# Attention operand loads split by head pairs with their own semaphores, and a later start for the next group's row-max work in the turn schedule

A Trainium2 kernel in raw Bass, reviewed for correctness before it was run.

## The reference

~~~python
import numpy as np
import jax
import jax.numpy as jnp
def _softmax(x, axis=-1):
    return jax.nn.softmax(x, axis=axis)
def _gelu(x):
    return jax.nn.gelu(x, approximate=True)
def _silu(x):
    return jax.nn.silu(x)
def _sigmoid(x):
    return jax.nn.sigmoid(x)
def _layernorm(x, axis=-1, eps=1e-05):
    m = jnp.mean(x, axis=axis, keepdims=True)
    v = jnp.var(x, axis=axis, keepdims=True)
    return (x - m) / jnp.sqrt(v + eps)
def _scatter_add(tgt, idx, src, axis=0):
    return tgt.at[idx].add(src)
def _segment_sum(src, seg, n):
    return jax.ops.segment_sum(src, seg, n)
kernel_name = 'mk_recurrent_d2_jaxref_r8_7bb7ac'
def setup_inputs(seed: int=0):
    np.random.seed(seed)
    _w = jnp.asarray
    def _L0_attn_setup():
        import jax, jax.numpy as jnp
        import numpy as np
        ROPE_THETA = 10000.0
        N_HEAD = 16
        def _rope(x, theta):
            T, D = (x.shape[-2], x.shape[-1])
            pos = jnp.arange(T, dtype=jnp.float32)
            inv_freq = 1.0 / theta ** (jnp.arange(0, D, 2, dtype=jnp.float32) / D)
            freqs = pos[:, None] * inv_freq[None, :]
            cos = jnp.cos(freqs).astype(x.dtype)[None, None]
            sin = jnp.sin(freqs).astype(x.dtype)[None, None]
            x_even = x[..., ::2]
            x_odd = x[..., 1::2]
            rot = jnp.stack((x_even * cos - x_odd * sin, x_even * sin + x_odd * cos), axis=-1)
            return rot.reshape(x.shape)
        key = jax.random.key(seed)
        ks = jax.random.split(key, 5)
        B, T, E = (4, 256, 128)
        s = 0.02
        return {'x': jax.random.normal(ks[0], (B, T, E), jnp.float32), 'Wqkv': jax.random.normal(ks[1], (E, 3 * E), jnp.float32) * s, 'bqkv': jax.random.normal(ks[2], (3 * E,), jnp.float32) * s, 'Wproj': jax.random.normal(ks[3], (E, E), jnp.float32) * s, 'bproj': jax.random.normal(ks[4], (E,), jnp.float32) * s}
    _L0_attn_in = _L0_attn_setup()
    def _L0_ffn_setup():
        import jax, jax.numpy as jnp
        import numpy as np
        B, SEQ, DIM = (2, 512, 128)
        E, S = (8, 64)
        HID = 4 * DIM
        SCALE = DIM ** 0.5
        def rmsnorm(x, gamma):
            n = jnp.linalg.norm(x, axis=-1, keepdims=True)
            return x / jnp.maximum(n, 1e-12) * SCALE * gamma
        key = jax.random.key(seed)
        ks = jax.random.split(key, 4)
        w_init = lambda k, shape: jax.random.normal(k, shape, dtype=jnp.float32) * 0.02
        return {'x': jax.random.normal(ks[0], (B, SEQ, DIM), dtype=jnp.float32), 'norm_gamma': jnp.ones((DIM,), jnp.float32), 'slot_norm_gamma': jnp.ones((DIM,), jnp.float32), 'slot_embeds': jax.random.normal(ks[1], (E, S, DIM), dtype=jnp.float32), 'w1': w_init(ks[2], (E, DIM, HID)), 'b1': jnp.zeros((E, HID), jnp.float32), 'w2': w_init(ks[3], (E, HID, DIM)), 'b2': jnp.zeros((E, DIM), jnp.float32)}
    _L0_ffn_in = _L0_ffn_setup()
    def _L1_attn_setup():
        import jax, jax.numpy as jnp
        import numpy as np
        B, T, D, H = (2, 256, 128, 16)
        Dh = D // H
        def _rope(q, k):
            t = q.shape[2]
            dh = q.shape[3]
            inv_freq = 1.0 / 10000.0 ** (jnp.arange(0, dh, 2, dtype=jnp.float32) / dh)
            pos = jnp.arange(t, dtype=jnp.float32)
            freqs = pos[:, None] * inv_freq[None, :]
            sin = jnp.sin(freqs)[None, None]
            cos = jnp.cos(freqs)[None, None]
            def rot(x):
                xe, xo = (x[..., ::2], x[..., 1::2])
                re = xe * cos - xo * sin
                ro = xe * sin + xo * cos
                return jnp.stack([re, ro], axis=-1).reshape(x.shape)
            return (rot(q), rot(k))
        key = jax.random.key(seed)
        k1, k2, k3 = jax.random.split(key, 3)
        s = 1.0 / np.sqrt(D)
        return {'x': jax.random.normal(k1, (B, T, D), dtype=jnp.float32), 'w_qkv': jax.random.normal(k2, (3 * D, D), dtype=jnp.float32) * s, 'b_qkv': jnp.zeros((3 * D,), dtype=jnp.float32), 'w_out': jax.random.normal(k3, (D, D), dtype=jnp.float32) * s, 'b_out': jnp.zeros((D,), dtype=jnp.float32)}
    _L1_attn_in = _L1_attn_setup()
    def _L1_ffn_setup():
        import jax, jax.numpy as jnp
        import numpy as np
        N_EXPERTS = 16
        TOPK = 2
        CAPACITY_FACTOR = 1.0
        EPS_GATE = 1e-06
        LN_EPS = 1e-05
        key = jax.random.key(seed)
        ks = jax.random.split(key, 8)
        B, S, D, F, E = (4, 256, 128, 512, N_EXPERTS)
        Fp = F // E
        s = 0.02
        return {'x': jax.random.normal(ks[0], (B, S, D), dtype=jnp.float32), 'wg': s * jax.random.normal(ks[1], (D, E), dtype=jnp.float32), 'bg': jnp.zeros((E,), dtype=jnp.float32), 'w1': s * jax.random.normal(ks[2], (E, D, Fp), dtype=jnp.float32), 'b1': jnp.zeros((E, Fp), dtype=jnp.float32), 'w2': s * jax.random.normal(ks[3], (E, Fp, D), dtype=jnp.float32), 'b2': jnp.zeros((E, D), dtype=jnp.float32), 'gamma': jnp.ones((D,), dtype=jnp.float32), 'beta': jnp.zeros((D,), dtype=jnp.float32)}
    _L1_ffn_in = _L1_ffn_setup()
    _d = {'L0_attn_x': _L0_attn_in['x'], 'L0_attn_Wqkv': _L0_attn_in['Wqkv'], 'L0_attn_bqkv': _L0_attn_in['bqkv'], 'L0_attn_Wproj': _L0_attn_in['Wproj'], 'L0_attn_bproj': _L0_attn_in['bproj'], 'L0_ffn_norm_gamma': _L0_ffn_in['norm_gamma'], 'L0_ffn_slot_norm_gamma': _L0_ffn_in['slot_norm_gamma'], 'L0_ffn_slot_embeds': _L0_ffn_in['slot_embeds'], 'L0_ffn_w1': _L0_ffn_in['w1'], 'L0_ffn_b1': _L0_ffn_in['b1'], 'L0_ffn_w2': _L0_ffn_in['w2'], 'L0_ffn_b2': _L0_ffn_in['b2'], 'L1_attn_w_qkv': _L1_attn_in['w_qkv'], 'L1_attn_b_qkv': _L1_attn_in['b_qkv'], 'L1_attn_w_out': _L1_attn_in['w_out'], 'L1_attn_b_out': _L1_attn_in['b_out'], 'L1_ffn_wg': _L1_ffn_in['wg'], 'L1_ffn_bg': _L1_ffn_in['bg'], 'L1_ffn_w1': _L1_ffn_in['w1'], 'L1_ffn_b1': _L1_ffn_in['b1'], 'L1_ffn_w2': _L1_ffn_in['w2'], 'L1_ffn_b2': _L1_ffn_in['b2'], 'L1_ffn_gamma': _L1_ffn_in['gamma'], 'L1_ffn_beta': _L1_ffn_in['beta']}
    _x0 = _d['L0_attn_x']
    _d['L0_attn_x'] = jax.random.normal(jax.random.fold_in(jax.random.key(seed), 1), (2, 1024, 128), dtype=_x0.dtype)
    del _x0
    return _d
def reference(L0_attn_x, L0_attn_Wqkv, L0_attn_bqkv, L0_attn_Wproj, L0_attn_bproj, L0_ffn_norm_gamma, L0_ffn_slot_norm_gamma, L0_ffn_slot_embeds, L0_ffn_w1, L0_ffn_b1, L0_ffn_w2, L0_ffn_b2, L1_attn_w_qkv, L1_attn_b_qkv, L1_attn_w_out, L1_attn_b_out, L1_ffn_wg, L1_ffn_bg, L1_ffn_w1, L1_ffn_b1, L1_ffn_w2, L1_ffn_b2, L1_ffn_gamma, L1_ffn_beta):
    def _L0_attn_ref(x, Wqkv, bqkv, Wproj, bproj):
        import jax, jax.numpy as jnp
        import numpy as np
        ROPE_THETA = 10000.0
        N_HEAD = 16
        def _rope(x, theta):
            T, D = (x.shape[-2], x.shape[-1])
            pos = jnp.arange(T, dtype=jnp.float32)
            inv_freq = 1.0 / theta ** (jnp.arange(0, D, 2, dtype=jnp.float32) / D)
            freqs = pos[:, None] * inv_freq[None, :]
            cos = jnp.cos(freqs).astype(x.dtype)[None, None]
            sin = jnp.sin(freqs).astype(x.dtype)[None, None]
            x_even = x[..., ::2]
            x_odd = x[..., 1::2]
            rot = jnp.stack((x_even * cos - x_odd * sin, x_even * sin + x_odd * cos), axis=-1)
            return rot.reshape(x.shape)
        B, T, E = x.shape
        H = N_HEAD
        D = E // H
        qkv = x @ Wqkv + bqkv
        q, k, v = jnp.split(qkv, 3, axis=-1)
        q = q.reshape(B, T, H, D).transpose(0, 2, 1, 3)
        k = k.reshape(B, T, H, D).transpose(0, 2, 1, 3)
        v = v.reshape(B, T, H, D).transpose(0, 2, 1, 3)
        q = _rope(q, ROPE_THETA)
        k = _rope(k, ROPE_THETA)
        scores = jnp.einsum('bhqd,bhkd->bhqk', q, k) * D ** (-0.5)
        causal = jnp.tril(jnp.ones((T, T), dtype=bool))
        scores = jnp.where(causal[None, None], scores, -jnp.inf)
        weights = jax.nn.softmax(scores, axis=-1)
        out = jnp.einsum('bhqk,bhkd->bhqd', weights, v)
        out = out.transpose(0, 2, 1, 3).reshape(B, T, E)
        return out @ Wproj + bproj
    def _L0_ffn_ref(x, norm_gamma, slot_norm_gamma, slot_embeds, w1, b1, w2, b2):
        import jax, jax.numpy as jnp
        import numpy as np
        B, SEQ, DIM = (2, 512, 128)
        E, S = (8, 64)
        HID = 4 * DIM
        SCALE = DIM ** 0.5
        def rmsnorm(x, gamma):
            n = jnp.linalg.norm(x, axis=-1, keepdims=True)
            return x / jnp.maximum(n, 1e-12) * SCALE * gamma
        xn = rmsnorm(x, norm_gamma)
        sn = rmsnorm(slot_embeds, slot_norm_gamma)
        logits = jnp.einsum('bnd,esd->bnes', xn, sn)
        dispatch = jax.nn.softmax(logits, axis=1)
        b, n, e, s = logits.shape
        combine = jax.nn.softmax(logits.reshape(b, n, e * s), axis=-1)
        slots = jnp.einsum('bnd,bnes->besd', xn, dispatch)
        h = jnp.einsum('besd,edh->besh', slots, w1) + b1[None, :, None, :]
        h = jax.nn.gelu(h, approximate=False)
        eo = jnp.einsum('besh,ehd->besd', h, w2) + b2[None, :, None, :]
        eo = eo.reshape(b, e * s, DIM)
        out = jnp.einsum('bmd,bnm->bnd', eo, combine)
        return out
    def _L1_attn_ref(x, w_qkv, b_qkv, w_out, b_out):
        import jax, jax.numpy as jnp
        import numpy as np
        B, T, D, H = (2, 256, 128, 16)
        Dh = D // H
        def _rope(q, k):
            t = q.shape[2]
            dh = q.shape[3]
            inv_freq = 1.0 / 10000.0 ** (jnp.arange(0, dh, 2, dtype=jnp.float32) / dh)
            pos = jnp.arange(t, dtype=jnp.float32)
            freqs = pos[:, None] * inv_freq[None, :]
            sin = jnp.sin(freqs)[None, None]
            cos = jnp.cos(freqs)[None, None]
            def rot(x):
                xe, xo = (x[..., ::2], x[..., 1::2])
                re = xe * cos - xo * sin
                ro = xe * sin + xo * cos
                return jnp.stack([re, ro], axis=-1).reshape(x.shape)
            return (rot(q), rot(k))
        b, t, d = x.shape
        qkv = x @ w_qkv.T + b_qkv
        q, k, v = jnp.split(qkv, 3, axis=-1)
        q = q.reshape(b, t, H, Dh).transpose(0, 2, 1, 3)
        k = k.reshape(b, t, H, Dh).transpose(0, 2, 1, 3)
        v = v.reshape(b, t, H, Dh).transpose(0, 2, 1, 3)
        q, k = _rope(q, k)
        scores = jnp.einsum('bhtd,bhsd->bhts', q, k) / jnp.sqrt(jnp.float32(Dh))
        causal = jnp.tril(jnp.ones((t, t), dtype=bool))[None, None]
        scores = jnp.where(causal, scores, -jnp.inf)
        probs = jax.nn.softmax(scores, axis=-1)
        out = jnp.einsum('bhts,bhsd->bhtd', probs, v)
        out = out.transpose(0, 2, 1, 3).reshape(b, t, d)
        return out @ w_out.T + b_out
    def _L1_ffn_ref(x, wg, bg, w1, b1, w2, b2, gamma, beta):
        import jax, jax.numpy as jnp
        import numpy as np
        N_EXPERTS = 16
        TOPK = 2
        CAPACITY_FACTOR = 1.0
        EPS_GATE = 1e-06
        LN_EPS = 1e-05
        B, S, D = x.shape
        E = wg.shape[1]
        capacity = int(CAPACITY_FACTOR * B)
        scores = jax.nn.softmax(x @ wg + bg, axis=-1)
        _, top_i = jax.lax.top_k(scores, TOPK)
        mask = jax.nn.one_hot(top_i, E, dtype=scores.dtype).sum(-2)
        masked = scores * mask
        denom = masked.sum(0, keepdims=True) + EPS_GATE
        route = masked / denom * capacity
        route_e = jnp.transpose(route, (2, 0, 1))
        max_len = S // 2
        _, seq_ids = jax.lax.top_k(route_e, max_len)
        seq_ids = jnp.sort(seq_ids, axis=-1)
        b_idx = jnp.arange(B)[None, :, None]
        xg = x[b_idx, seq_ids]
        h = jnp.einsum('ebld,edf->eblf', xg, w1) + b1[:, None, None, :]
        h = jax.nn.gelu(h, approximate=False)
        out = jnp.einsum('eblf,efd->ebld', h, w2) + b2[:, None, None, :]
        outs = jnp.zeros_like(x).at[b_idx, seq_ids].add(out)
        z = x + outs
        mu = z.mean(-1, keepdims=True)
        var = ((z - mu) ** 2).mean(-1, keepdims=True)
        return (z - mu) / jnp.sqrt(var + LN_EPS) * gamma + beta
    x = L0_attn_x
    xn = _layernorm(x, axis=-1)
    s = _L0_attn_ref(xn, L0_attn_Wqkv, L0_attn_bqkv, L0_attn_Wproj, L0_attn_bproj)
    g = _silu(_L0_ffn_ref(xn, L0_ffn_norm_gamma, L0_ffn_slot_norm_gamma, L0_ffn_slot_embeds, L0_ffn_w1, L0_ffn_b1, L0_ffn_w2, L0_ffn_b2))
    x = x + s * g
    xn = _layernorm(x, axis=-1)
    s = _L1_attn_ref(xn, L1_attn_w_qkv, L1_attn_b_qkv, L1_attn_w_out, L1_attn_b_out)
    g = _silu(_L1_ffn_ref(xn, L1_ffn_wg, L1_ffn_bg, L1_ffn_w1, L1_ffn_b1, L1_ffn_w2, L1_ffn_b2, L1_ffn_gamma, L1_ffn_beta))
    x = x + s * g
    return x
_drawn_inputs = setup_inputs
def setup_inputs(seed=0):
    import zlib
    import numpy as np
    out = dict(_drawn_inputs(seed))
    spreads = {'L0_ffn_norm_gamma': (1.0, 0.6),
     'L0_ffn_slot_norm_gamma': (1.0, 0.6),
     'L0_ffn_b1': (0.0, 0.8),
     'L0_ffn_b2': (0.0, 0.8),
     'L1_attn_b_qkv': (0.0, 0.8),
     'L1_attn_b_out': (0.0, 0.8),
     'L1_ffn_bg': (0.0, 1.836),
     'L1_ffn_b1': (0.0, 2.0),
     'L1_ffn_b2': (0.0, 2.0),
     'L1_ffn_gamma': (1.0, 0.6),
     'L1_ffn_beta': (0.0, 2.0)}
    factors = {'L0_attn_Wqkv': 8.0,
     'L0_attn_bqkv': 8.0,
     'L0_attn_Wproj': 8.0,
     'L0_attn_bproj': 8.0,
     'L0_ffn_slot_embeds': 8.0,
     'L0_ffn_w1': 8.0,
     'L0_ffn_w2': 8.0,
     'L1_ffn_w1': 24.609,
     'L1_ffn_w2': 19.399,
     'L1_attn_w_qkv': 3.207,
     'L1_ffn_wg': 5.668}
    for name, (base, spread) in spreads.items():
        noise = np.random.default_rng([zlib.crc32(name.encode()), seed]).standard_normal(out[name].shape)
        drawn = base * np.exp(spread * noise) if base else spread * noise
        out[name] = jnp.asarray(drawn.astype(out[name].dtype))
    for name, factor in factors.items():
        out[name] = (out[name] * factor).astype(out[name].dtype)
    return out
~~~

## The kernel before

This version passed the check below.

Parts that the change does not touch are left out, as marked.

~~~python
from contextlib import ExitStack
import concourse.bass as bass
import numpy as np
from concourse import mybir
F32 = mybir.dt.float32
BF16 = mybir.dt.bfloat16
I32 = mybir.dt.int32
ALU = mybir.AluOpType
ACT = mybir.ActivationFunctionType
AX = mybir.AxisListType
P = 128
B, T, E = 2, 1024, 128
NT = B * T // P
TB = T // P
H, D = 16, 8
HG = 4
GB = H // HG
NG = B * GB
SCALE = float(D) ** -0.5
TERMS = 9
KR = TERMS * D
KM = KR + 2
VC = D + 1
VP = 32
NEG = -1.0e30
BANK = 512
LN_EPS = 1e-5
ROOT = float(E) ** 0.5
NE0, SL0, HID0 = 8, 64, 512
NB0 = NE0 * SL0 // P
HC0 = HID0 // P
NE1, F1 = 16, 32
FC1 = NE1 * F1 // P
CAP = T // 2
QC = 4
QW = T // QC
BITS = 30
STEPS = [
    [(0, 0, 0)],
    [(1, 128, 0), (7, 896, 896)],
    [(2, 256, 0), (6, 768, 768)],
    [(3, 384, 0), (5, 640, 640)],
    [(4, 512, 0)],
]
WIDTH = [1024, 1024, 1024, 1024, 512]
MAX_COST = 40
FEED = 600
SLOT = [0, 1, 0, 1, 2]
NX = len(STEPS) * HG
MAXES = [
    ([(0, 0, 128), (4, 512, 128)], 0),
    ([(1, 0, 256), (5, 512, 256)], 1),
    ([(2, 0, 384)], 2),
    ([(6, 512, 384)], 10),
    ([(3, 0, 512)], 3),
    ([(4, 0, 512)], 4),
    ([(5, 0, 512)], 5),
    ([(6, 0, 512)], 6),
    ([(7, 0, 512)], 7),
    ([(7, 512, 512)], 11),
]
NM = len(MAXES) * HG
MT = NM + 1
def pv_rows(step):
    rows = []
    for j, q0, col in STEPS[step]:
        if q0 < BANK:
            rows.append((j, q0, BANK - q0, col))
            rows.append((j, BANK, BANK, col + BANK - q0))
        else:
            rows.append((j, q0, T - q0, col))
    return rows
def turn_order(has_prev, has_this, has_next):
    work = []
    for n in range(NX):
        s, h = divmod(n, HG)
        if has_this:
            work.append((("exp", n), WIDTH[s] + P))
        if s == 0 and h == 1 and has_prev:
            work.append((("pv", 1, len(STEPS) - 1, 0), 2 * BANK))
        if s == 0 and h == 3 and has_prev:
            work.append((("out",), 2 * BANK))
        if s >= 1 and has_this:
            rows = len(pv_rows(s - 1))
            for k, (_, _, w, _) in enumerate(pv_rows(s - 1)):
                if h == HG - min(rows, HG - 1) + k:
                    work.append((("pv", 0, s - 1, k), 4 * w))
    order, m, done, given = [], 0, 0, 0
    work.append((None, 0))
    for item, columns in work:
        while has_next and m < NM and (given <= done + FEED or item is None):
            width = sum(w for _, _, w in MAXES[m % len(MAXES)][0])
            order.append(("max", m))
            m, given, done = m + 1, given + width * MAX_COST // 16 + 150, done + width + P
            if m == NM:
                late = len(order)
        if item is not None:
            order.append(item)
            done += columns
    if has_next:
        order.insert(min(len(order), late + 3), ("shift",))
    return order
class Group:
    def __init__(self, g, r, nth):
        self.g, self.r, self.nth = g, r, nth
    def next(self):
        return Group(self.g + 1, 1 - self.r, self.nth + self.r)
def all_turns(eng, turn):
    turn(Group(-1, 1, 0), False, False, True)
    turn(Group(0, 0, 1), False, True, True)
    with eng.Fori(0, NG // 2 - 1) as it:
        turn(Group(it * 2 + 1, 1, it + 1), True, True, True)
        turn(Group(it * 2 + 2, 0, it + 2), True, True, True)
    turn(Group(NG - 1, 1, NG // 2), True, True, False)
    turn(Group(NG, 0, NG // 2 + 1), True, False, False)
class Chain:
    def __init__(self, eng, sem):
        self.eng, self.sem, self.n = eng, sem, 0
    def link(self, ins):
        self.n += 1
        ins.then_inc(self.sem, 1)
        self.eng.wait_ge(self.sem, self.n)
def wait(eng, sem, value):
    if not isinstance(value, int) or value > 0:
        eng.wait_ge(sem, value)
class Named:
    pass
def block_kernel(nc, a, out):
    ctx = ExitStack()
    with ctx:
        def sb(name, shape, dt=F32):
            return ctx.enter_context(nc.sbuf_tensor(name, shape, dt))
        def sem(name):
            return ctx.enter_context(nc.semaphore(name))
        q_dram = [nc.dram_tensor(f"q_thirds{n}", [3, B * E, T], BF16, kind="Internal").ap() for n in range(2)]
        k_dram = [nc.dram_tensor(f"k_thirds{n}", [3, B * E, T], BF16, kind="Internal").ap() for n in range(2)]
        x = sb("x", [P, NT, E])
        xn = sb("xn", [P, NT, E])
        xnT = sb("xnT", [P, NT * P])
        rot = sb("rot", [P, 2, T])
        ident = sb("ident", [P, P])
        identb = sb("identb", [P, P], BF16)
        maskq = sb("maskq", [P, P], BF16)
        maskk = sb("maskk", [P, P], BF16)
        gate = sb("gate", [P, NT, E])
        small = sb("small", [P, 16, 16])
        mv = sb("mv", [P, NT, 2])
        bnst = sb("bnst", [P, NT, 6])
        wqk = sb("wqk", [P, 4, E])
# ... lines 150 to 163 left out
        R3 = sb("R3", [P, 4608])
        qop = R1[:, 0:4096].bitcast(BF16).rearrange("p (r h t) -> p r h t", r=2, h=HG)
        kop = R1[:, 4096:8192].bitcast(BF16).rearrange("p (r h t) -> p r h t", r=2, h=HG)
        probs = [R2[:, 0:4096].rearrange("p (h t) -> p h t", h=HG),
                 R2[:, 4096:8192].rearrange("p (h t) -> p h t", h=HG),
# ... lines 169 to 184 left out
        hidT = R3[:, 0:1024].rearrange("p (r c n) -> p r c n", r=2, c=HC0)
        eo = disp.rearrange("p r i c -> p (r i c)")[:, 0:1024].rearrange("p (b k d) -> p b k d", b=B, k=NB0)
        semb = R3[:, 3072:3584].rearrange("p (k d) -> p k d", k=NB0)
        semT = R3[:, 3584:4096]
        b2b = R3[:, 4096:4608].rearrange("p (k d) -> p k d", k=NB0)
        gam0 = sb("gam0", [P, 2, E])
        b1c = sb("b1c", [P, NE0, HC0])
        rhid = R2[:, 0:8192].rearrange("p (f t) -> p f t", f=FC1)
        z = R2[:, 8192:10240].rearrange("p (t e) -> p t e", t=NT)
        route = R2[:, 10240:10496].rearrange("p (i b e) -> p i b e", i=TB, b=B)
        sc = [R2[:, 10496 + 256 * n:10752 + 256 * n].rearrange("p (t e) -> p t e", t=NT) for n in range(6)]
        rows = R2[:, 12288:12544]
        hit = R2[:, 12544:12800]
        greater = R2[:, 12800:13056]
        equal = R2[:, 13056:13312]
        prefix = R2[:, 13312:13568]
        nought = R2[:, 13568:13824]
        taken = R2[:, 13824:14080]
        takenb = R2[:, 14080:14208].bitcast(BF16)
        rw1 = R3[:, 0:512]
        rw2 = R3[:, 512:1024].rearrange("p (f d) -> p f d", f=FC1)
        rb2 = R2[:, 14336:15360].rearrange("p (q b d) -> p q b d", q=QC, b=B)
        gam1 = R3[:, 1280:1408]
        bet1 = R3[:, 1408:1536]
        blocksum = R3[:, 1536:1664]
        before = R3[:, 1664:1792]
        bgb = R3[:, 1792:1808]
        wg = R3[:, 1808:1824]
        rb1 = R3[:, 1824:1828]
        rank = R3[:, 1832:1848].rearrange("p (o e) -> p o e", o=1)
        spread = R3[:, 2048:4096].bitcast(BF16).rearrange("p (q b f c) -> p q b f c", q=QC, b=B, f=FC1)
        word = sb("word", [P, 4], I32)
        fbit = sb("fbit", [P, 1])
        count = sb("count", [P, 2])
        need = sb("need", [P, 1])
        ps = ctx.enter_context(nc.psum_tensor("ps", [P, 8, BANK], F32))
        flat = ps[:, :, :].rearrange("p n c -> p (n c)")
        def bank(n):
            return ps[:, n, :]
        def quarter(n, k):
            return ps[:, n, P * k:P * k + P]
        S = []
        for L in range(2):
            s = Named()
            s.weights = sem(f"weights{L}")
            s.ffn_weights = sem(f"ffn_weights{L}")
            s.variance = sem(f"variance{L}")
            s.deviation = sem(f"deviation{L}")
            s.xn = sem(f"xn{L}")
            s.xn_tr = sem(f"xn_tr{L}")
            s.xnT = sem(f"xnT{L}")
            s.v_ps = sem(f"v_ps{L}")
            s.v = sem(f"v{L}")
            s.qk_ps = sem(f"qk_ps{L}")
            s.roped = sem(f"roped{L}")
            s.summed = sem(f"summed{L}")
            s.high = sem(f"high{L}")
            s.less_high = sem(f"less_high{L}")
            s.middle = sem(f"middle{L}")
            s.low = sem(f"low{L}")
            s.stored = [sem(f"stored{L}_{r}") for r in range(2)]
            s.loaded = [sem(f"loaded{L}_{r}") for r in range(2)]
            s.shifted = [sem(f"shifted{L}_{r}") for r in range(2)]
            s.kop_ones = sem(f"kop_ones{L}")
            s.vgrp = sem(f"vgrp{L}")
            s.max_ps = sem(f"max_ps{L}")
            s.max_read = sem(f"max_read{L}")
            s.max_own = sem(f"max_own{L}")
            s.shift = sem(f"shift{L}")
            s.shift_tr = sem(f"shift_tr{L}")
            s.shift_read = sem(f"shift_read{L}")
            s.exp_ps = sem(f"exp_ps{L}")
            s.exp = sem(f"exp{L}")
            s.pv = sem(f"pv{L}")
            s.outT = sem(f"outT{L}")
            s.out_tr = sem(f"out_tr{L}")
            s.out_own = sem(f"out_own{L}")
            s.att = sem(f"att{L}")
            s.att_tr = sem(f"att_tr{L}")
            s.attT = sem(f"attT{L}")
            s.proj = sem(f"proj{L}")
            s.gate = sem(f"gate{L}")
            s.x = sem(f"x{L}")
            S.append(s)
        names0 = ("xr xr_tr xrT emb_sq emb_dev emb emb_tr embT lg_ps row_max comb comb_tr combT lt_ps col_max dispT "
                  "disp_tr disp slot_ps slots slot_tr slotsT hid_ps hid eo_ps eo mix_ps rsum").split()
        s0 = Named()
        for n in names0:
            s0.__dict__[n] = sem("soft_" + n)
        names1 = ("lg_ps logit e_s route route_tr rows count total offs taken hid_ps hid rep_ps masked out_ps z "
                  "var dev pre own").split()
        s1 = Named()
        for n in names1:
            s1.__dict__[n] = sem("routed_" + n)
        s_const = sem("constants")
        s_x = sem("x_in")
        s_vpad = sem("value_padding")
        s_dve = sem("vector_own")
        s_pool = sem("pool_own")
        s_out = sem("out_stored")
        block = ctx.enter_context(nc.Block())
        @block.sync
        def _(sp):
            sp.dma_start(x[:, :, :], a["x"].rearrange("b (i p) e -> p (b i) e", p=P)).then_inc(s_x, 16)
            for dst, name in ((ident, "ident"), (identb, "identb"), (maskq, "maskq"), (maskk, "maskk")):
                sp.dma_start(dst[:, :], a[name]).then_inc(s_const, 16)
            sp.dma_start(rot[:, :, :], a["rot"]).then_inc(s_const, 16)
            def load_block_weights(L, s):
                if L:
                    sp.wait_ge(S[0].proj, 4)
                sp.dma_start(wqk[:, :, :], a[f"wqk{L}"]).then_inc(s.weights, 16)
                sp.dma_start(wv[:, :], a[f"wv{L}"]).then_inc(s.weights, 16)
                sp.dma_start(wp[:, :], a[f"wp{L}"]).then_inc(s.weights, 16)
                sp.dma_start(bqk[:, :], a[f"bqk{L}"]).then_inc(s.weights, 16)
                sp.dma_start(bvb[:, :], a[f"bvb{L}"]).then_inc(s.weights, 16)
                if L:
                    sp.wait_ge(S[0].x, 4)
                sp.dma_start(bpb[:, :], a[f"bpb{L}"]).then_inc(s.weights, 16)
            def store_thirds(L, s):
                for c in range(4):
                    b, half = divmod(c, 2)
                    sp.wait_ge(s.low, c + 1)
                    for n, dram in enumerate((q_dram[L], k_dram[L])):
                        sp.dma_start(dram[:, b * E:b * E + E, half * BANK:half * BANK + BANK].rearrange("a e t -> e a t"),
                                     third[:, c % 2, n, :, :]).then_inc(s.stored[c % 2], 16)
            def load_operands(L, s, g, r):
                q_rows = q_dram[L][:, bass.ds(g * (HG * D), HG * D), :].rearrange("a (d h) t -> a d (h t)", h=HG)
                k_rows = k_dram[L][:, bass.ds(g * (HG * D), HG * D), :].rearrange("a (d h) t -> a d (h t)", h=HG)
                for i in range(3):
                    rows_i = slice(3 * D * i, 3 * D * i + 3 * D)
                    sp.dma_start(qop[rows_i, r, :, :].rearrange("p h t -> p (h t)"),
                                 q_rows[i:i + 1].to_broadcast([3, D, HG * T])).then_inc(s.loaded[r], 16)
                    sp.dma_start(kop[rows_i, r, :, :].rearrange("p h t -> p (h t)"), k_rows).then_inc(s.loaded[r], 16)
            load_block_weights(0, S[0])
            sp.dma_start(semb, a["slot_emb"]).then_inc(s0.emb_sq, 16)
            sp.dma_start(gam0[:, :, :], a["gam0"]).then_inc(S[0].ffn_weights, 16)
            sp.dma_start(w1s, a["w1_0"]).then_inc(S[0].ffn_weights, 16)
            sp.dma_start(w2s, a["w2_0"]).then_inc(S[0].ffn_weights, 16)
            sp.dma_start(b1c[:, :, :], a["b1_0"]).then_inc(S[0].ffn_weights, 16)
            sp.dma_start(b2b, a["b2_0"]).then_inc(S[0].ffn_weights, 16)
            for L in range(2):
                s = S[L]
                if L:
                    load_block_weights(1, s)
                    for dst, name in ((wg, "wg"), (bgb, "bgb"), (rw1, "rw1"), (rw2, "rw2"), (rb1, "rb1"), (rb2, "rb2"),
                                      (gam1, "gam1"), (bet1, "bet1"), (blocksum, "blocksum"), (before, "before"),
                                      (rank, "rank"), (spread, "spread")):
                        sp.dma_start(dst, a[name]).then_inc(s.ffn_weights, 16)
                store_thirds(L, s)
                sp.wait_ge(s.kop_ones, 2)
                for r in range(2):
                    sp.wait_ge(s.stored[r], 64)
                load_operands(L, s, 0, 0)
                load_operands(L, s, 1, 1)
                with sp.Fori(0, NG // 2 - 1) as it:
                    for r in range(2):
                        sp.wait_ge(s.exp_ps, it * (2 * NX) + NX * (r + 1))
                        load_operands(L, s, it * 2 + (2 + r), r)
            for c in range(4):
                sp.wait_ge(S[1].x, c + 1)
                b, half = divmod(c, 2)
                sp.dma_start(out[b, half * BANK:half * BANK + BANK, :].rearrange("(i p) e -> p i e", p=P),
                             x[:, 4 * c:4 * c + 4, :]).then_inc(s_out, 16)
            sp.wait_ge(s_out, 64)
        @block.gpsimd
        def _(pool):
            pool.memset(vgrp[:, 0], 0.0)
            pool.memset(vgrp[:, 1], 0.0)
            pool.memset(vals[:, :, :, :], 1.0).then_inc(s_vpad, 1)
            pool.wait_ge(s_vpad, 1)
            for L in range(2):
                s = S[L]
                for c in range(4):
                    r = c % 2
                    pool.wait_ge(s.roped, c + 1)
                    pool.tensor_tensor(rope[:, r, 0], rope[:, r, 0], rope[:, r, 1], ALU.add).then_inc(s.summed, 1)
                    pool.wait_ge(s.summed, c + 1)
                    pool.wait_ge(s.high, c + 1)
                    pool.tensor_tensor(rope[:, r, 0], rope[:, r, 0], third[:, r, :, 0, :],
                                       ALU.subtract).then_inc(s.less_high, 1)
                    pool.wait_ge(s.less_high, c + 1)
                    pool.wait_ge(s.middle, c + 1)
                    pool.tensor_tensor(third[:, r, :, 2, :], rope[:, r, 0], third[:, r, :, 1, :],
                                       ALU.subtract).then_inc(s.low, 1)
                if L == 0:
                    pool.wait_ge(s0.eo_ps, NE0)
                else:
                    pool.wait_ge(S[0].exp_ps, NG * NX)
                pool.wait_ge(s.low, 4)
                for r in range(2):
                    pool.memset(kop[64:KM, r], 1.0).then_inc(s.kop_ones, 1)
                pool.wait_ge(s.kop_ones, 2)
                pool.wait_ge(s.v, NT)
                if L:
# ... lines 379 to 390 left out
        def _(act):
# ... lines 392 to 473 left out
            def attention(L, s):
                def turn(now, has_prev, has_this, has_next):
                    for what, *arg in turn_order(has_prev, has_this, has_next):
                        if what == "exp":
                            n = arg[0]
                            step, h = divmod(n, HG)
                            w = WIDTH[step]
# ... lines 481 to 488 left out
                        elif what == "shift":
                            new = now.next()
                            act.wait_ge(s.shift_tr, new.g + 1)
                            act.activation(shiftT, bank(4 + new.r)[0:2 * HG, :].bitcast(BF16), ACT.Copy
                                           ).then_inc(s.shift_read, 1)
                            act.wait_ge(s.shift_read, new.g + 1)
                            for part in range(2):
                                act.dma_start(qop[KR + part:KR + part + 1, new.r, :, :],
                                              shiftT[HG * part:HG * part + HG, :]).then_inc(s.shifted[new.r], 16)
                all_turns(act, turn)
                for c in range(4):
                    act.wait_ge(s.att_tr, c + 1)
                    act.activation(attT[:, BANK * c:BANK * c + BANK], bank(c), ACT.Copy).then_inc(s.attT, 1)
            for L in range(2):
# ... lines 503 to 505 left out
                if L == 0:
                    soft_experts()
                else:
                    routed_experts()
                attention(L, S[L])
        @block.vector
        def _(dve):
            own = Chain(dve, s_dve)
            def normalise(src, var_sem, dev_sem, dst, done):
                for t in range(NT):
                    last = dve.bn_stats(bnst[:, t, :], src[:, t, :])
# ... lines 517 to 528 left out
                for t in range(NT):
                    last = dve.tensor_scalar(dst[:, t, :], src[:, t, :], mv[:, t, 0:1], small[:, 10, t:t + 1],
                                             ALU.subtract, ALU.mult)
                    if done is not None:
                        last.then_inc(done, 1)
                return last
            def rotate(L, s):
# ... lines 536 to 576 left out
            def soft_experts():
# ... lines 578 to 602 left out
                for k in range(NB0):
                    dve.wait_ge(s0.eo_ps, 2 * k + 2)
                    dve.tensor_tensor(eo[:, :, k, :], bank(4 + k % 2)[:, 0:B * E].rearrange("p (b d) -> p b d", b=B),
                                      b2b[:, k, :].unsqueeze(1).to_broadcast([P, B, E]), ALU.add).then_inc(s0.eo, 1)
            def routes():
                logit, soft, low, pick1, pick2, tmp = sc
                wide = [P, NT, NE1]
                row = small[:, 5, :]
                spread_row = row.unsqueeze(2).to_broadcast(wide)
                ranks = rank.to_broadcast(wide)
                dve.wait_ge(S[1].ffn_weights, 16 * 12)
                dve.wait_ge(s1.lg_ps, 1)
                own.link(dve.tensor_tensor(logit, bank(0)[:, 0:NT * NE1].rearrange("p (t e) -> p t e", t=NT),
                                           bgb.unsqueeze(1).to_broadcast(wide), ALU.add))
                own.link(dve.tensor_reduce(row, logit, AX.X, ALU.max))
                dve.tensor_tensor(logit, logit, spread_row, ALU.subtract).then_inc(s1.logit, 1)
# ... lines 619 to 677 left out
            def routed_experts():
                for c in range(4):
                    for f in range(FC1):
                        n = c * FC1 + f
                        dve.wait_ge(s1.rep_ps, n + 1)
                        dve.wait_ge(s1.hid, n + 1)
                        span = rhid[:, f, BANK * c:BANK * c + BANK]
                        dve.tensor_tensor(span, span, bank(n % 2), ALU.mult).then_inc(s1.masked, 1)
                for c in range(4):
                    dve.wait_ge(s1.out_ps, c + 1)
# ... lines 688 to 693 left out
                for c in range(4):
                    four = z[:, 4 * c:4 * c + 4, :]
                    last = dve.tensor_tensor(four, four, gam1.unsqueeze(1).to_broadcast([P, 4, E]), ALU.mult)
                own.link(last)
                for c in range(4):
                    four = z[:, 4 * c:4 * c + 4, :]
                    dve.tensor_tensor(four, four, bet1.unsqueeze(1).to_broadcast([P, 4, E]), ALU.add
                                      ).then_inc(s1.pre, 1)
            def attention(L, s):
                def turn(now, has_prev, has_this, has_next):
                    new = now.next()
                    for what, *arg in turn_order(has_prev, has_this, has_next):
                        if what == "max":
                            h, m = divmod(arg[0], len(MAXES))
                            segments, col = MAXES[m]
                            n, w = len(segments), segments[0][2]
                            dve.wait_ge(s.max_ps, new.g * NM + (arg[0] + 1))
                            src = bank(4 + (new.r + arg[0]) % 2)[:, 0:n * w].rearrange("p (n w) -> p n w", n=n)
                            dst = maxes[:, h, col:col + 8 * (n - 1) + 1:8] if n > 1 else maxes[:, h, col:col + 1]
                            dve.tensor_reduce(dst, src, AX.X, ALU.max).then_inc(s.max_read, 1)
                            if arg[0] == NM - 1:
                                dve.wait_ge(s.max_read, new.g * NM + NM)
                                late = maxes[:, :, 4:8]
                                dve.tensor_tensor(late, late, maxes[:, :, 8:12], ALU.max).then_inc(s.max_own, 1)
                                dve.wait_ge(s.max_own, new.g * 2 + 1)
                                top = maxes[:, :, 0:TB].rearrange("p h i -> p i h")
                                dve.tensor_scalar(shift[:, :, 0, :], top, -1.0, None, ALU.mult).then_inc(s.max_own, 1)
                                dve.wait_ge(s.max_own, new.g * 2 + 2)
                                dve.scalar_tensor_tensor(shift[:, :, 1, :], top, -1.0, shift[:, :, 0, :],
                                                         ALU.mult, ALU.subtract).then_inc(s.shift, 1)
                        elif what == "out":
# ... lines 725 to 729 left out
                            dve.tensor_tensor(dst, tr[:, :, :, 0:D],
                                              rden[:, :, :].unsqueeze(3).to_broadcast([P, TB, HG, D]), ALU.mult
                                              ).then_inc(s.att, 1)
                all_turns(dve, turn)
            def add_gated(L, s):
                dve.wait_ge(s.gate, NT)
                for c in range(4):
                    dve.wait_ge(s.proj, c + 1)
                    four = slice(4 * c, 4 * c + 4)
                    own.link(dve.tensor_tensor(prod[:, four, :], bank(4 + c).rearrange("p (t e) -> p t e", t=4),
                                               bpb[:, :].unsqueeze(1).to_broadcast([P, 4, E]), ALU.add))
                    own.link(dve.tensor_tensor(prod[:, four, :], prod[:, four, :], gate[:, four, :], ALU.mult))
                    dve.tensor_tensor(x[:, four, :], x[:, four, :], prod[:, four, :], ALU.add).then_inc(s.x, 1)
                dve.wait_ge(s.x, 4)
            dve.wait_ge(s_x, 16)
            for L in range(2):
# ... lines 746 to 748 left out
                if L == 0:
                    dve.wait_ge(s.xn, NT)
                    root_mean_square()
                    soft_experts()
                else:
                    routes()
                    search()
# ... lines 756 to 759 left out
        def _(pe):
# ... lines 761 to 881 left out
                    hidden(n)
                pe.wait_ge(s1.route, 1)
                for i in range(TB):
                    last = pe.transpose(flat[0:B * NE1, BANK + P * i:BANK + P * i + P],
                                        route[:, i].rearrange("p b e -> p (b e)"), ident[:, :])
                last.then_inc(s1.route_tr, 1)
                with pe.Fori(0, BITS) as it:
                    pe.wait_ge(s1.count, it + 1)
                    mm(bank(3)[:, 0:1], blocksum, count[:, 0:1]).then_inc(s1.total, 1)
                pe.wait_ge(s1.count, BITS + 1)
                mm(bank(3)[:, 1:2], blocksum, count[:, 0:1], True, False)
                mm(bank(3)[:, 1:2], before, count[:, 1:2], False, True).then_inc(s1.offs, 1)
                pe.wait_ge(s1.taken, 1)
                for c in range(4):
                    b = c // 2
                    for f in range(FC1):
                        n = c * FC1 + f
                        if n >= 2:
                            pe.wait_ge(s1.masked, n - 1)
                        for j in range(2):
                            q = 2 * (c % 2) + j
                            last = mm(bank(n % 2)[:, QW * j:QW * j + QW], spread[:, q, b, f, :], takenb)
                        last.then_inc(s1.rep_ps, 1)
                pe.wait_ge(s1.hid, 4 * FC1)
                for c in range(4):
                    pe.wait_ge(s1.masked, 4 * (c + 1))
                    for k in range(4):
                        t = 4 * c + k
                        b, i = divmod(t, TB)
                        for f in range(FC1):
                            mm(quarter(4 + c, k), rhid[:, f, P * t:P * t + P], rw2[:, f, :], f == 0, False)
                        q, half = divmod(i, 2)
                        last = mm(quarter(4 + c, k), taken[:, P * half:P * half + P], rb2[:, q, b, :], False, True)
                    last.then_inc(s1.out_ps, 1)
                pe.wait_ge(s1.z, 4)
            def attention(L, s):
                def turn(now, has_prev, has_this, has_next):
                    new = now.next()
                    for what, *arg in turn_order(has_prev, has_this, has_next):
                        if what == "exp":
                            n = arg[0]
                            step, h = divmod(n, HG)
                            if n == 0:
                                pe.wait_ge(s.shifted[now.r], now.nth * 32)
                            wait(pe, s.exp, now.g * NX + (n - 1))
                            for j, q0, col in STEPS[step]:
                                c = col
                                while c < col + T - q0:
                                    w = min(BANK - c % BANK, col + T - q0 - c)
                                    q = q0 + c - col
                                    diag = c == col
                                    last = mm(flat[:, 1024 * (n % 2) + c:1024 * (n % 2) + c + w],
                                              kop[0:KM, now.r, h, P * j:P * j + P], qop[0:KM, now.r, h, q:q + w],
                                              True, not diag)
                                    if diag:
                                        last = mm(flat[:, 1024 * (n % 2) + c:1024 * (n % 2) + c + P],
                                                  identb[:, :], maskk[:, :], False, True)
                                    c += w
                            last.then_inc(s.exp_ps, 1)
                        elif what == "max":
                            h, m = divmod(arg[0], len(MAXES))
                            if arg[0] == 0:
                                pe.wait_ge(s.loaded[new.r], new.nth * 96)
                            if arg[0] == 0:
                                wait(pe, s.max_read, new.g * NM)
                            elif arg[0] == 1:
                                wait(pe, s.shift_read, new.g)
                            else:
                                pe.wait_ge(s.max_read, new.g * NM + (arg[0] - 1))
                            dst = bank(4 + (new.r + arg[0]) % 2)
                            c = 0
                            for i, k0, w in MAXES[m][0]:
                                diag = k0 + w == P * (i + 1)
                                last = mm(dst[:, c:c + w], qop[0:KR, new.r, h, P * i:P * i + P],
                                          kop[0:KR, new.r, h, k0:k0 + w], True, not diag)
                                if diag:
                                    last = mm(dst[:, c + w - P:c + w], identb[:, :], maskq[:, :], False, True)
                                c += w
                            last.then_inc(s.max_ps, 1)
                        elif what == "shift":
                            pe.wait_ge(s.shift, new.g + 1)
                            dst = bank(4 + new.r)[0:2 * HG, :].bitcast(BF16)
                            for i in range(TB):
                                last = pe.transpose(dst[:, P * i:P * i + P],
                                                    shift[:, i].rearrange("p a h -> p (a h)"), identb[:, :])
                            last.then_inc(s.shift_tr, 1)
                        elif what == "pv":
                            back, step, row = arg
                            g, r, nth = now.g - back, (now.r + back) % 2, now.nth
                            if step == 0 and row == 0:
                                pe.wait_ge(s.vgrp, g + 1)
                                wait(pe, s.att, g)
                            if row == 0:
                                pe.wait_ge(s.exp, g * NX + HG * (step + 1))
                            j, q, w, col = pv_rows(step)[row]
                            half = q // BANK
                            done = j == (3 if half == 0 else 4)
                            for h in range(HG):
                                last = mm(ps[VP * h:VP * h + VP, 6 + half, q % BANK:q % BANK + w],
                                          vgrp[:, r, j, h, :], probs[SLOT[step]][:, h, col:col + w],
                                          j == 0, done)
                            if row == len(pv_rows(step)) - 1:
                                last.then_inc(s.pv, 1)
                        elif what == "out":
                            pe.wait_ge(s.outT, now.g)
                            for i in range(TB):
                                last = pe.transpose(quarter(6 + i // 4, i % 4), outT[:, P * i:P * i + P], ident[:, :])
                            last.then_inc(s.out_tr, 1)
                all_turns(pe, turn)
                pe.wait_ge(s.att, NG)
                for c in range(4):
                    for k in range(4):
                        b, i = divmod(4 * c + k, TB)
                        last = pe.transpose(quarter(c, k), att[:, i, GB * b:GB * b + GB, :].rearrange("p g c -> p (g c)"), ident[:, :])
                    last.then_inc(s.att_tr, 1)
                for c in range(4):
                    pe.wait_ge(s.attT, c + 1)
                    for k in range(4):
                        t = 4 * c + k
                        last = mm(quarter(4 + c, k), attT[:, P * t:P * t + P], wp[:, :])
                    last.then_inc(s.proj, 1)
            pe.wait_ge(s_const, 80)
            for L in range(2):
                s = S[L]
                tokens_T(s)
                project(L, s)
                if L == 0:
                    soft_experts()
                else:
                    routed_experts()
                attention(L, s)
# ... lines 1013 to 1038 left out
def layouts(i):
# ... lines 1040 to 1042 left out
    for L in range(2):
        if L == 0:
            w, bias, wp, bp = i["L0_attn_Wqkv"], i["L0_attn_bqkv"], i["L0_attn_Wproj"], i["L0_attn_bproj"]
        else:
            w, bias, wp, bp = i["L1_attn_w_qkv"].T, i["L1_attn_b_qkv"], i["L1_attn_w_out"].T, i["L1_attn_b_out"]
        q, k, v = w[:, :E], w[:, E:2 * E], w[:, 2 * E:]
# ... lines 1049 to 1075 left out
def kernel(**inputs):
# ... lines 1077 to 1082 left out
    a = {k[3:]: nc.dram_tensor(k, v.shape, mybir.dt.from_np(v.dtype), kind="ExternalInput").ap()
         for k, v in arrays.items()}
    out = nc.dram_tensor("out", (B, T, E), F32, kind="ExternalOutput").ap()
# ... lines 1086 to 1089 left out
~~~

## The change

While one group of four heads is being exponentiated, the kernel also computes row maxima for the next group, whose operands must first arrive from DRAM. The change loads each group's `qop` and `kop` in two halves of two heads, each half counted on its own semaphore, so that the maxima of heads 0 and 1 can start before heads 2 and 3 have landed. It also starts the schedule's `given` counter at `START` whenever a current group exists. The first max items then fall behind a few exp items, and PE does not stall on a load that has only just been issued.

~~~diff
--- before.py
+++ after.py
@@ -44,8 +44,9 @@
 ]
 WIDTH = [1024, 1024, 1024, 1024, 512]
 MAX_COST = 40
 FEED = 600
+START = 4000
 SLOT = [0, 1, 0, 1, 2]
 NX = len(STEPS) * HG
 MAXES = [
     ([(0, 0, 128), (4, 512, 128)], 0),
@@ -84,9 +85,9 @@
             rows = len(pv_rows(s - 1))
             for k, (_, _, w, _) in enumerate(pv_rows(s - 1)):
                 if h == HG - min(rows, HG - 1) + k:
                     work.append((("pv", 0, s - 1, k), 4 * w))
-    order, m, done, given = [], 0, 0, 0
+    order, m, done, given = [], 0, 0, START if has_this else 0
     work.append((None, 0))
     for item, columns in work:
         while has_next and m < NM and (given <= done + FEED or item is None):
             width = sum(w for _, _, w in MAXES[m % len(MAXES)][0])
@@ -242,9 +243,9 @@
             s.less_high = sem(f"less_high{L}")
             s.middle = sem(f"middle{L}")
             s.low = sem(f"low{L}")
             s.stored = [sem(f"stored{L}_{r}") for r in range(2)]
-            s.loaded = [sem(f"loaded{L}_{r}") for r in range(2)]
+            s.loaded = [[sem(f"loaded{L}_{r}_{n}") for n in range(2)] for r in range(2)]
             s.shifted = [sem(f"shifted{L}_{r}") for r in range(2)]
             s.kop_ones = sem(f"kop_ones{L}")
             s.vgrp = sem(f"vgrp{L}")
             s.max_ps = sem(f"max_ps{L}")
@@ -309,13 +310,17 @@
                                      third[:, c % 2, n, :, :]).then_inc(s.stored[c % 2], 16)
             def load_operands(L, s, g, r):
                 q_rows = q_dram[L][:, bass.ds(g * (HG * D), HG * D), :].rearrange("a (d h) t -> a d (h t)", h=HG)
                 k_rows = k_dram[L][:, bass.ds(g * (HG * D), HG * D), :].rearrange("a (d h) t -> a d (h t)", h=HG)
-                for i in range(3):
-                    rows_i = slice(3 * D * i, 3 * D * i + 3 * D)
-                    sp.dma_start(qop[rows_i, r, :, :].rearrange("p h t -> p (h t)"),
-                                 q_rows[i:i + 1].to_broadcast([3, D, HG * T])).then_inc(s.loaded[r], 16)
-                    sp.dma_start(kop[rows_i, r, :, :].rearrange("p h t -> p (h t)"), k_rows).then_inc(s.loaded[r], 16)
+                for n in range(2):
+                    heads = slice(2 * n, 2 * n + 2)
+                    span = slice(2 * n * T, 2 * n * T + 2 * T)
+                    for i in range(3):
+                        rows_i = slice(3 * D * i, 3 * D * i + 3 * D)
+                        sp.dma_start(qop[rows_i, r, heads, :].rearrange("p h t -> p (h t)"),
+                                     q_rows[i:i + 1, :, span].to_broadcast([3, D, 2 * T])).then_inc(s.loaded[r][n], 16)
+                        sp.dma_start(kop[rows_i, r, heads, :].rearrange("p h t -> p (h t)"),
+                                     k_rows[:, :, span]).then_inc(s.loaded[r][n], 16)
             load_block_weights(0, S[0])
             sp.dma_start(semb, a["slot_emb"]).then_inc(s0.emb_sq, 16)
             sp.dma_start(gam0[:, :, :], a["gam0"]).then_inc(S[0].ffn_weights, 16)
             sp.dma_start(w1s, a["w1_0"]).then_inc(S[0].ffn_weights, 16)
@@ -939,10 +944,10 @@
                                     c += w
                             last.then_inc(s.exp_ps, 1)
                         elif what == "max":
                             h, m = divmod(arg[0], len(MAXES))
-                            if arg[0] == 0:
-                                pe.wait_ge(s.loaded[new.r], new.nth * 96)
+                            if arg[0] % (NM // 2) == 0:
+                                pe.wait_ge(s.loaded[new.r][arg[0] // (NM // 2)], new.nth * 96)
                             if arg[0] == 0:
                                 wait(pe, s.max_read, new.g * NM)
                             elif arg[0] == 1:
                                 wait(pe, s.shift_read, new.g)
~~~

## The check

The check is the build for the chip, then a run in the instruction-level simulator with its race detector on. The run must end, and the outputs must be finite and agree with the reference within bounds. The ways it can end:

A. it passes
B. a data race: two accesses to the same memory (SBUF, PSUM or DRAM) that nothing orders, a PSUM bank conflict among them
C. a semaphore race: a wait that different increments can meet, or an increment or clear that is not ordered with a wait and can change what the wait sees
D. deadlock or hang: instructions wait on each other for ever, whether the build finds the cycle, the simulator stops, or the run times out
E. NaN or inf turns up in an output or on the way
F. wrong values: finite, but they differ from the reference by more than the check allows
G. a read of memory that was never written or still holds another tile's data, or an access out of bounds
H. the build refuses the kernel: no space, an operand or instruction that the hardware rules do not allow, or a check of the builder such as low-precision accumulation
I. the chip stops the program with an error

## The review, before the run

**Load counts.** `load_operands` issues, per half `n`, three `i` steps of one `qop` and one `kop` DMA, so 6 × 16 = 96 on `s.loaded[r][n]`. PE waits `new.nth * 96`. `Group.next` gives `nth` 1, 1, 2, 2, … for groups 0, 1, 2, 3, …. SP loads groups 0 and 1, then 2 to 7 over three trips, so each `[r][n]` ends at 384 against a last wait of 4 × 96. The wait always asks for the full total of all DMAs issued so far, so no partial count can satisfy it.

**Which half is awaited.** NM = 40, so `arg[0] % (NM // 2) == 0` fires at 0 and 20. `divmod(20, 10)` is head 2, and half 1 is `slice(2, 4)`. Maxes 0 to 19 read heads 0 and 1 only, so the half still in flight covers disjoint bytes. Exps read all heads, but PE passed both waits in the previous turn.

**Overwriting operands.** SP reloads buffer `r` only after `sp.wait_ge(s.exp_ps, it * (2 * NX) + NX * (r + 1))`, when the last exp of the old group has completed. Both loaded waits for that group precede those exps in PE order, so the next increments cannot meet an old wait. The ACT shift DMA writes partitions 72 and 73; the loads write 0 to 71.

**Shapes.** `q_rows` is [3, 8, 4096] with h and t contiguous, so `span` selects exactly heads 2n and 2n+1. The broadcast is [3, 8, 2048] into [24, 2048], 49,152 elements on each side. The old code already paired [3, 8, 4096] with [24, 4096]. The source rows are no longer back to back, but three dimensions suffice. The SBUF side keeps partitions in dim 0, as the Trainium skill's SBUF page requires.

**Schedule.** PE, ACT and DVE all build their order from the same `turn_order`, so a shift in position cannot make them disagree. With `given` = 4000, `done` reaches 3328 after the previous group's last pv and 4480 after exp 2, so max 0 and max 1 come just before exp 3. Maxes 2 and 3 come before `out`. All 40 maxes add 52,080 to `given` and 23,552 to `done`. The other items total 39,424, or 37,376 without a previous group. The last max is placed once roughly 31,150 item columns are done, near exp 15 to 17, so `late` is set and the shift falls inside step 4. Even otherwise, `(None, 0)` flushes the rest.

**Banks 4 and 5.** Max 0 uses the bank of the old max 39 and waits `max_read` ≥ `new.g * NM`. Max 1 uses the old shift's bank and waits `shift_read` ≥ `new.g`. The shift waits for `s.shift`, which follows every `max_read`. None of this depends on where the items sit among exps. Exps use banks 0 to 3; pv and out use 6 and 7.

**Deadlock.** PE's shift waits on DVE, whose earlier items are maxes and `out`, all already issued by PE. ACT's shift waits only on that PE item. PE's exp n waits for n − 1 exps, which ACT reaches in the same order. Next turn's exp 0 waits `shifted`, whose DMA ACT issued in the turn before. No cycle appears.

**Small buffers.** `maxes`, `shift` and `shiftT` are reused only after the next turn's max or exp, which PE issues after the old shift or after waiting `shifted`. The later placement keeps that order.

**Resources and numerics.** Visible semaphores go from 138 to 142, below the 256 on the core, of which some are reserved. No arithmetic or accumulation flag changes.

**Least trust.** The dynamically offset, column-sliced DMA sources in the SP loop deserve the least trust. They double the number of register-addressed DMAs and lose the collapsed source rows, which only the builder can finally confirm. Any omitted line still using `s.loaded[r]` as a semaphore would also break the build. The shown users are all converted.

A 92%, B 2%, C 1%, D 1%, E 0.5%, F 1%, G 0.5%, H 2%, I 0%

Forecast: A

## The result

The version passed the check.

## Why

The pass rests on two changes that stay apart. One moves work within an order that all engines share. The other splits a count, and each read still waits for the heads that it touches.

**Half loads against their readers.** `max` item 20 is the first to touch head 2, because `divmod(20, 10)` gives h = 2. The guard `if arg[0] % (NM // 2) == 0` fires at items 0 and 20 and picks half 0, then half 1. `heads = slice(2 * n, 2 * n + 2)` writes the same heads. Had the wait stayed at `arg[0] == 0` on half 0 alone, items 20 to 39 would have read heads 2 and 3 with nothing ordering them after the load.

**The count.** Each half still gets six DMAs, three for `qop` and three for `kop`. That is 96 per group, so `new.nth * 96` stays the full total. `nth` for groups 0 to 7 runs 1, 1, 2, 2, 3, 3, 4, 4. SP loads two groups ahead of its loop and six in three trips, so each semaphore ends at 384. Halving the target to 48 along with the heads would have let PE pass with three or more DMAs still out.

**Reuse of the buffers.** SP reloads buffer r only after `sp.wait_ge(s.exp_ps, it * (2 * NX) + NX * (r + 1))`. PE runs the maxima of a group in the turn before its exps. The last exp therefore comes after every other read of both halves, and both loaded waits for that group are long past. Each exp reads one head, and every step runs through all four: half 1 is last read by exp 19 and half 0 by exp 17, so releasing half 1 on any earlier exp count, or half 0 before exp 17, would have failed.

**The later start.** `START` changes only where `max` and `shift` fall in `turn_order`. The PE, ACT and DVE code shown calls that function with the same flags, so the lists agree whatever the value. The closing `(None, 0)` item places any maxima left over, so `late` is always set when there is a next group. In the opening turn that item is the only one, so `if has_this else 0` does not alter its order.

**Banks 4 and 5.** The rules go by item number, not by position among the exps. Item 0 takes the bank of the previous item 39 and waits on `s.max_read`. Item 1 takes the bank of the previous shift and waits on `s.shift_read`. The shift follows all forty reads through `s.shift`.

**Small buffers.** `shiftT` is rewritten after the next turn's `shift_tr`. PE reaches that only after exp 0, which waits for `s.shifted`, so the earlier DMA out of `shiftT` has ended. A `START` that put the shift later still would keep this.

**Shapes.** In `q_rows`, h and t form one contiguous run of 4096 per d. `span` takes 2048 of it, which is two whole heads. Each side holds 24 × 2048 elements.

The evidence does not settle whether the new order is faster; no timing is shown. Some ACT and DVE attention lines are left out, so their share rests on the pass itself. The version before, with whole loads and no `START`, passed; no run with half loads and another `START`, or with whole loads and this `START`, is shown (not run).

## On a chip

By the Trainium skill's page "DMA: Bandwidth & Descriptors", a DMA carries about 2 µs of fixed cost (a fit made on the GpSimd path, while these are issued from SP), and a leading broadcast of 3 copies confines a DMA to at most three engines. Each group now takes twelve smaller DMAs instead of six, so whether `START` hides the load on a chip is open. Ordering should carry over by the code, since every loaded wait asks for the full total; no chip run is shown.

## The review in hindsight

The forecast was right. The deciding step was tying item 20 to head 2 and to `slice(2, 4)`, together with the observation that the wait "always asks for the full total of all DMAs issued so far". Together with the paragraph on overwriting operands, that closed both the data race and the semaphore race for the split. The bank argument by item number was the other support, because it holds for any placement.

One schedule detail is too general. "max 0 and max 1 come just before exp 3" is true only with a previous group. In the turn of group 0, `done` is 3456 after exp 2. Max 0 then fits (4000 ≤ 4056), but max 1 does not (4790 > 4440). Nothing in the verdict hung on it.

The review gave the shared order as the reason the engines cannot disagree, which is enough. The exact placement arithmetic matters for speed and to show that `late` is set, and the `(None, 0)` item guarantees the latter by itself.

## What to carry to other kernels

When one load is split into parts with separate semaphores, check three mappings: which part each reader touches first, which semaphore it waits on there, and whether the target is still the full sum of increments for that part. Also check that the release for reloading still follows the last reader of every part. When work is moved in a static schedule, look first at whether every engine builds its list from the same function, and whether bank and buffer waits go by item number or depend on position.
